# A change to a kernel

A Trainium2 kernel in Tile for eight cores. Each change is traced through the code before it is run; then its result is given, and at the end why.

## The inputs

From the reference program:

~~~python
kernel_name = 'mk_seq_postln_d1_jaxref_r4_3b8f8a'
~~~

The reference program's inputs, by name, type and shape, before any split over the cores:

~~~text
L0_attn_hidden_states: bfloat16 [8, 512, 512]
L0_attn_in_proj_w: bfloat16 [2048, 512]
L0_attn_conv_w: bfloat16 [1024, 4]
L0_attn_conv_b: bfloat16 [1024]
L0_attn_x_proj_w: bfloat16 [64, 1024]
L0_attn_dt_proj_w: bfloat16 [1024, 32]
L0_attn_dt_proj_b: bfloat16 [1024]
L0_attn_A_log: bfloat16 [1024, 16]
L0_attn_D: bfloat16 [1024]
L0_attn_out_proj_w: bfloat16 [512, 1024]
L0_ffn_gate_w: bfloat16 [8, 512]
L0_ffn_expert_w: bfloat16 [8, 512, 512]
L0_ffn_expert_b: bfloat16 [8, 512]
~~~

## The kernel

This version passes the check below.

~~~python
from concourse import mybir
import concourse.bass as bass
F32 = mybir.dt.float32
BF = mybir.dt.bfloat16
FH = mybir.dt.float16
AF = mybir.ActivationFunctionType
ALU = mybir.AluOpType
AX = ("core_a", "core_b", "hbm")
T = 128
NCH = 4
M = 8
NS = 16
NG = NCH * M * 4
NPE = 8
def input_shard_spec():
    return {
        "L0_attn_hidden_states": (AX, None, None),
        "L0_ffn_expert_w": (AX, None, None),
        "L0_attn_out_proj_w": (None, AX),
    }
def kernel(tc, ins, outs):
    nc = tc.nc
    PS = bass.MemoryType.PSUM
    g = {k.split("_", 2)[2] if k.startswith("L0_attn") or k.startswith("L0_ffn") else k: v for k, v in ins.items()}
    hid, w_in, conv_w, conv_b = g["hidden_states"], g["in_proj_w"], g["conv_w"], g["conv_b"]
    w_x, w_dt, b_dt, A_log, D_, w_o = g["x_proj_w"], g["dt_proj_w"], g["dt_proj_b"], g["A_log"], g["D"], g["out_proj_w"]
    gate_w, ew, eb = g["gate_w"], g["expert_w"], g["expert_b"]
    out = outs[0]
    groups = [list(range(8))]
    from contextlib import ExitStack
    with ExitStack() as st:
        pool = lambda name, bufs, **k: st.enter_context(tc.tile_pool(name=name, bufs=bufs, **k))
        cst = pool("cst", 1)
        stg = pool("stg", 2)
        wk = pool("wk", 2)
        wk1 = pool("wk1", 1)
        wk3 = pool("wk3", 3)
        dr = pool("dr", 2, space=bass.MemoryType.DRAM)
        pA = pool("pA", 1, space=PS)
        pB = pool("pB", 2, space=PS)
        pY = pool("pY", 1, space=PS)
        pM = pool("pM", 4, space=PS)
        st.enter_context(tc.manual_schedule(engines=None))
        x_sb = cst.tile([128, NCH, 512], BF, name="x_sb")
        ident = cst.tile([128, 128], BF, name="ident")
        identh = cst.tile([128, 128], FH, name="identh")
        ones = cst.tile([128, T], BF, name="ones")
        cw16 = cst.tile([128, M, 5], BF, name="cw16")
        cw = cst.tile([128, M, 5], F32, name="cw")
        smallw = wk.tile([128, 2048], BF, name="h")
        xpn = smallw[:, 0:1024]
        dtn = smallw[:, 1024:2048].rearrange("p (m k) -> p m k", m=M)
        al = cst.tile([128, M, NS], BF, name="al")
        A32 = cst.tile([128, M, NS], F32, name="A32")
        D16 = cst.tile([128, M], BF, name="D16")
        gwn = wk3.tile([128, 512], BF, name="te")
        ebp = cst.tile([128, 512], BF, name="ebp")
        bias1 = cst.tile([128, 1], F32, name="bias1")
        g16 = cst.tile([128, 128], BF, name="g16")
        wT = cst.tile([128, 4, 2048], BF, name="wT")
        wall = cst.tile([128, 8, 5, 512], BF, name="wall")
        Dw = cst.tile([128, M, 5, 128], BF, name="Dw")
        DA = cst.tile([128, M, NPE, 128], BF, name="DA")
        DD = cst.tile([128, M, 128], BF, name="DD")
        xpT = cst.tile([128, M, 128], BF, name="xpT")
        dtT = cst.tile([128, 1024], BF, name="dtT")
        gwT = cst.tile([128, 4, 128], BF, name="gwT")
        hl = cst.tile([128, M, NS], BF, name="hl")
        NDA = 8
        dAb = [cst.tile([128, 4, T], F32, name=f"dA{i}") for i in range(NDA)]
        py4 = pY.tile([128, 4, T], F32, name="py4")
        wxs = stg.tile([128, 8, 512], BF, name="stg")
        wzs = stg.tile([128, 8, 512], BF, name="stg")
        nc.sync.dma_start(out=x_sb[:, 0, :], in_=hid[0, 0:128, :])
        def ld_wx(i):
            nc.sync.dma_start(out=wxs[:, 2 * i:2 * i + 2, :], in_=w_in[256 * i:256 * i + 256, :].rearrange("(m p) k -> p m k", p=128))
        for i in range(4):
            ld_wx(i)
        nc.scalar.dma_start(out=cw16[:, :, 0:4], in_=conv_w[:, :].rearrange("(m p) k -> p m k", p=128))
        nc.scalar.dma_start(out=cw16[:, :, 4:5], in_=conv_b[:].rearrange("(m p o) -> p m o", p=128, o=1))
        nc.scalar.dma_start(out=al[:], in_=A_log[:, :].rearrange("(m p) n -> p m n", p=128))
        nc.gpsimd.memset(ident[:], 1.0)
        nc.gpsimd.affine_select(out=ident[:], in_=ident[:], pattern=[[-1, 128]], compare_op=ALU.is_equal, fill=0.0, base=0, channel_multiplier=1)
        nc.gpsimd.memset(bias1[:], 1.0)
        nc.gpsimd.affine_select(out=bias1[:], in_=bias1[:], pattern=[[0, 1]], compare_op=ALU.is_equal, fill=0.0, base=-32, channel_multiplier=1)
        nc.vector.memset(smallw[:], 0.0)
        nc.vector.memset(ones[:], 1.0)
        nc.vector.memset(gwn[:], 0.0)
        nc.vector.memset(ebp[:], 0.0)
        nc.vector.memset(g16[:], 0.0)
        for i in range(NDA):
            nc.vector.memset(dAb[i][:, :, 0:1], 0.0)
        nc.sync.dma_start(out=xpn[0:32, :], in_=w_x[0:32, :])
        nc.sync.dma_start(out=xpn[64:80, :], in_=w_x[48:64, :])
        nc.sync.dma_start(out=xpn[96:112, :], in_=w_x[32:48, :])
        nc.sync.dma_start(out=dtn[:, :, 0:32], in_=w_dt[:, :].rearrange("(m p) k -> p m k", p=128))
        nc.sync.dma_start(out=dtn[:, :, 32:33], in_=b_dt[:].rearrange("(m p o) -> p m o", p=128, o=1))
        for i in range(2):
            nc.sync.dma_start(out=wzs[:, 4 * i:4 * i + 4, :], in_=w_in[1024 + 512 * i:1536 + 512 * i, :].rearrange("(m p) k -> p m k", p=128))
        nc.sync.dma_start(out=D16[:], in_=D_[:].rearrange("(m p) -> p m", p=128))
        nc.sync.dma_start(out=x_sb[:, 1:4, :], in_=hid[0, 128:512, :].rearrange("(c p) k -> p c k", p=128))
        nc.sync.dma_start(out=gwn[0:8, :], in_=gate_w[:, :])
        alt = [0]
        def pmt(dt=F32, shape=(4, 128)):
            if wide[0]:
                alt[0] = (alt[0] + 1) % 7
                p, nm = [(pM, "pm"), (pB, "pb"), (pM, "pm"), (pA, "pa"), (pM, "pm"), (pB, "pb"), (pM, "pm")][alt[0]]
                return p.tile([128, *shape], dt, name=nm)
            return pM.tile([128, *shape], dt, name="pm")
        wide = [True]
        def acopy(d, s):
            nc.scalar.copy(d, s)
        def vcopy(d, s):
            nc.vector.tensor_copy(d, s)
        def transpose4(dst, srcs, ev, dt=BF):
            p = pmt(dt)
            for j, s in enumerate(srcs):
                nc.tensor.transpose(p[:, j, :], s, (ident if dt == BF else identh)[:])
            ev(dst, p[:])
        def load_exp_ln(sid=6):
            nc.scalar.add_instruction(mybir.InstLoadActFuncSet(name=nc.get_next_instruction_name(), act_func_set_id=sid, engine=mybir.EngineType.Activation))
        def prep_w(half, m, ev):
            src = wzs if half else wxs
            mm = half * 8 + m
            transpose4(wT[:, :, mm * 128:(mm + 1) * 128], [src[:, m, kt * 128:(kt + 1) * 128] for kt in range(4)], ev)
        def prep_Dw(hf):
            for m, k in [(m, k) for m in range(hf * 4, hf * 4 + 4) for k in range(4)] + [(m, 4) for m in range(hf * 4, hf * 4 + 4)]:
                if True:
                    nc.vector.tensor_scalar(out=Dw[:, m, k, :], in0=ident[:], scalar1=cw[:, m, k:k + 1], scalar2=None, op0=ALU.mult)
        def prep_Dw_p(hf):
            sl = slice(hf * 4, hf * 4 + 4)
            nc.gpsimd.tensor_tensor(out=Dw[:, sl], in0=ident[:].unsqueeze(1).unsqueeze(1).to_broadcast([128, 4, 5, 128]),
                                    in1=cw16[:, sl].unsqueeze(3).to_broadcast([128, 4, 5, 128]), op=ALU.mult)
        def prep_xpT(hf, ev):
            transpose4(xpT[:, hf * 4:hf * 4 + 4, :], [xpn[:, (hf * 4 + j) * 128:(hf * 4 + j + 1) * 128] for j in range(4)], ev)
        def prep_dtT(hf, ev):
            transpose4(dtT[:, hf * 512:(hf + 1) * 512].rearrange("p (j d) -> p j d", j=4), [dtn[:, hf * 4 + j, :] for j in range(4)], ev)
        def prep_DA_v(m):
            for i in range(NPE):
                n = i + 4 * (i // 4)
                nc.vector.tensor_scalar(out=DA[:, m, i, :], in0=ident[:], scalar1=A32[:, m, n:n + 1], scalar2=None, op0=ALU.mult)
        def prep_DA_p(m):
            for i in range(2):
                nc.gpsimd.tensor_tensor(out=DA[:, m, 4 * i:4 * i + 4, :], in0=ident[:].unsqueeze(1).to_broadcast([128, 4, 128]),
                                        in1=A32[:, m, 8 * i:8 * i + 4].unsqueeze(2).to_broadcast([128, 4, 128]), op=ALU.mult)
        def prep_DD():
            nc.gpsimd.tensor_tensor(out=DD[:], in0=ident[:].unsqueeze(1).to_broadcast([128, M, 128]),
                                    in1=D16[:].unsqueeze(2).to_broadcast([128, M, 128]), op=ALU.mult)
        own = {}
        def own_load():
            own["n"] = stg.tile([128, 8, 512], BF, name="stg")
            nc.sync.dma_start(out=own["n"][:, 0:4, :], in_=ew[0].rearrange("(a p) k -> p a k", p=128))
            nc.sync.dma_start(out=own["n"][:, 4, :].rearrange("p (a k) -> p a k", a=4), in_=w_o[:, :].rearrange("(a p) k -> p a k", p=128))
            nc.sync.dma_start(out=ebp[0:8, :], in_=eb[:, :])
            own["t"] = stg.tile([128, 8, 512], BF, name="stg")
        def own_T(i):
            n, t = own["n"], own["t"]
            if i < 4:
                srcs = [n[:, a, i * 128:(i + 1) * 128] for a in range(4)]
            else:
                srcs = [n[:, 4, a * 128:(a + 1) * 128] for a in range(4)]
            transpose4(t[:, i, :].rearrange("p (a o) -> p a o", a=4), srcs, acopy)
        def own_send():
            with tc.collective(replica_groups=groups, shared_outs=[wall[:]], sems=1) as cc:
                (recv,) = cc.sems
                inc = cc.remote_dma_broadcast_einops(wall[:], own["t"][:, 0:5, :], remote_sem=recv, repeat="R p a f -> S p R a f")
                cc.wait_inc(recv, inc, acquire=[wall[:]])
        def prep_gate():
            transpose4(gwT[:], [gwn[:, kt * 128:(kt + 1) * 128] for kt in range(4)], acopy)
        S = [dict() for _ in range(NCH)]
        def pro_xT(c):
            s = S[c]
            s["xT"] = wk1.tile([128, 4, T], BF, name="xT")
            transpose4(s["xT"][:], [x_sb[:, c, kt * 128:(kt + 1) * 128] for kt in range(4)], acopy)
            s["xin"] = wk.tile([128, M, 3 + T], FH, name="xin")
            if c == 0:
                nc.gpsimd.memset(s["xin"][:, :, 0:3], 0.0)
            else:
                nc.gpsimd.tensor_copy(s["xin"][:, :, 0:3], S[c - 1]["xin"][:, :, T:T + 3])
        def mm_w(c, p, j, m):
            for kt in range(4):
                nc.tensor.matmul(p[:, j, :], wT[:, kt, m * 128:(m + 1) * 128], S[c]["xT"][:, kt, :], start=(kt == 0), stop=(kt == 3))
        def pro_in(c, i, ev=acopy):
            s = S[c]
            if i % 2 == 0:
                s["pin"] = pmt()
            p = s["pin"]
            for j in (2 * (i % 2), 2 * (i % 2) + 1):
                mm_w(c, p, j, (i // 2) * 4 + j)
            if i % 2:
                hf = i // 2
                ev(s["xin"][:, hf * 4:hf * 4 + 4, 3:3 + T], p[:])
        def pro_conv(c, i):
            s = S[c]
            if i % 2 == 0:
                s["pc", i // 2] = pmt()
            p = s["pc", i // 2]
            for j in (2 * (i % 2), 2 * (i % 2) + 1):
                m = (i // 2) * 4 + j
                for k in range(4):
                    nc.tensor.matmul(p[:, j, :], Dw[:, m, k, :], s["xin"][:, m, k:k + T], start=(k == 0), stop=False)
                nc.tensor.matmul(p[:, j, :], Dw[:, m, 4, :], ones[:], start=False, stop=True)
        def pro_z(c, i):
            s = S[c]
            if i % 2 == 0:
                s["pz", i // 2] = pmt()
            for j in (2 * (i % 2), 2 * (i % 2) + 1):
                mm_w(c, s["pz", i // 2], j, 8 + (i // 2) * 4 + j)
            if i == 0:
                s["sz"] = wk.tile([128, M, T], FH, name="sz")
            if i % 2:
                hf = i // 2
                acopy(s["sz"][:, hf * 4:hf * 4 + 4, :], s["pz", hf][:])
        def silu_x(c, hf):
            s = S[c]
            if hf == 0:
                s["xc"] = wk.tile([128, M, T], FH, name="xc")
            nc.scalar.activation(s["xc"][:, hf * 4:hf * 4 + 4, :], s["pc", hf][:], AF.Silu)
        def silu_z(c):
            sz = S[c]["sz"]
            nc.scalar.activation(sz[:], sz[:], AF.Silu)
        def pro_silu(c):
            silu_x(c, 0)
            silu_x(c, 1)
            silu_z(c)
            load_exp_ln()
        def pro_xp(c):
            s = S[c]
            xc = s["xc"]
            p = pmt(F32, (512,))
            for m in range(M):
                nc.tensor.matmul(p[:, 0:T], xpT[:, m, :], xc[:, m, :], start=(m == 0), stop=(m == M - 1))
            for m in range(M):
                nc.tensor.matmul(p[:, T:T + NS], xc[:, m, :], xpT[:, m, 96:112], start=(m == 0), stop=(m == M - 1))
            s["dtC"] = wk.tile([128, T], BF, name="dtC")
            s["BT"] = wk.tile([128, NS], F32, name="BT")
            if c == 0:
                nc.vector.tensor_scalar(out=s["dtC"][:], in0=p[:, 0:T], scalar1=bias1[:], scalar2=None, op0=ALU.add)
                nc.vector.tensor_copy(s["BT"][:], p[:, T:T + NS])
            else:
                nc.scalar.activation(s["dtC"][:], p[:, 0:T], AF.Identity, bias=bias1[:])
                nc.scalar.copy(s["BT"][:], p[:, T:T + NS])
            cd = dr.tile([NS, T], BF, name="cd")
            nc.sync.dma_start(out=cd[:], in_=s["dtC"][64:80, :])
            s["Cb"] = wk.tile([128, NS, T], BF, name="Cb")
            nc.sync.dma_start(out=s["Cb"][:], in_=cd[:].partition_broadcast(128))
        def pro_Bd(c, q):
            s = S[c]
            if q == 0:
                s["Bd"] = wk.tile([128, NS, T], BF, name="Bd")
            if c == 0:
                for n in range(4 * q, 4 * q + 4):
                    nc.vector.tensor_scalar(out=s["Bd"][:, n, :], in0=ident[:], scalar1=s["BT"][:, n:n + 1], scalar2=None, op0=ALU.mult)
            else:
                nc.gpsimd.tensor_tensor(out=s["Bd"][:, 4 * q:4 * q + 4, :], in0=ident[:].unsqueeze(1).to_broadcast([128, 4, 128]),
                                        in1=s["BT"][:, 4 * q:4 * q + 4].unsqueeze(2).to_broadcast([128, 4, 128]), op=ALU.mult)
        def pro_dt(c, hf):
            s = S[c]
            if hf == 0:
                s["dl"] = wk.tile([128, M, T], BF, name="dl")
            p = pmt()
            for j in range(4):
                m = hf * 4 + j
                nc.tensor.matmul(p[:, j, :], dtT[:, m * 128:(m + 1) * 128], s["dtC"][:], start=True, stop=True)
            a = wk.tile([128, 4, T], F32, name="spa")
            nc.scalar.activation(a[:], p[:], AF.Abs)
            nc.scalar.activation(a[:], a[:], AF.Exp, scale=-1.0)
            nc.scalar.activation(a[:], a[:], AF.Ln, bias=1.0)
            s["spp", hf] = (p, a)
        def pro_sp(c, hf):
            s = S[c]
            p, a = s["spp", hf]
            sl = slice(hf * 4, hf * 4 + 4)
            nc.vector.scalar_tensor_tensor(out=s["dl"][:, sl, :], in0=p[:], scalar=0.0, in1=a[:], op0=ALU.max, op1=ALU.add)
            u = wk.tile([128, 4, T], BF, name="u")
            nc.vector.tensor_tensor(out=u[:], in0=s["dl"][:, sl, :], in1=s["xc"][:, sl, :], op=ALU.mult)
            s["u", hf] = u
        def pro_u(c, hf):
            s = S[c]
            if hf == 0:
                s["uT"] = wk.tile([128, 1024], BF, name="uT")
            transpose4(s["uT"][:, hf * 512:(hf + 1) * 512].rearrange("p (j d) -> p j d", j=4), [s["u", hf][:, j, :] for j in range(4)], acopy)
        def pro_da0(c):
            s = S[c]
            e = wk1.tile([128, M, NS], F32, name="e0")
            nc.gpsimd.tensor_tensor(out=e[:], in0=A32[:], in1=s["dl"][:, :, 0:1].to_broadcast([128, M, NS]), op=ALU.mult)
            s["da0"] = wk1.tile([128, M, NS], F32, name="da0")
            nc.scalar.activation(s["da0"][:], e[:], AF.Exp)
        gt = {}
        def on_pe(G):
            return G % 2 == 0
        def g_pa(G):
            c, m, q = G // 32, (G // 4) % 8, G % 4
            s = S[c]
            pa = pA.tile([128, 4, T], F32, name="pa")
            for j in range(4):
                nc.tensor.matmul(pa[:, j, :], DA[:, m, 2 * q + j, :], s["dl"][:, m, :], start=True, stop=True)
            s["pa", m, q] = pa
        def g_exp(G):
            c, m, q = G // 32, (G // 4) % 8, G % 4
            dA = dAb[G % NDA]
            if on_pe(G):
                nc.scalar.activation(dA[:, :, 1:], S[c]["pa", m, q][:, :, 1:], AF.Exp)
            else:
                for j in range(4):
                    n = 4 * q + j
                    nc.scalar.activation(dA[:, j, 1:], S[c]["dl"][:, m, 1:], AF.Exp, scale=A32[:, m, n:n + 1])
        def g_pb(G):
            c, m, q = G // 32, (G // 4) % 8, G % 4
            s = S[c]
            pb = pB.tile([128, 4, T], F32, name="pb")
            nc.tensor.matmul(pb[:].rearrange("p a t -> p (a t)"), s["uT"][:, m * 128:(m + 1) * 128],
                             s["Bd"][:, 4 * q:4 * q + 4, :].rearrange("p a t -> p (a t)"), start=True, stop=(c == 0))
            if c > 0:
                nc.tensor.matmul(pb[:, :, 0], ident[:], gt[c, m][:, 4 * q:4 * q + 4], start=False, stop=True)
            s["pb", m, q] = pb
        def g_gt(c, m):
            if 0 < c < NCH:
                gt[c, m] = wk3.tile([128, NS], BF, name="gt")
                nc.gpsimd.tensor_tensor(out=gt[c, m][:], in0=S[c]["da0"][:, m, :], in1=hl[:, m, :], op=ALU.mult)
        def g_scan(G):
            c, m, q = G // 32, (G // 4) % 8, G % 4
            s = S[c]
            if q == 0:
                s["h", m] = wk.tile([128, NS, T], BF, name="h")
            nc.vector.tensor_tensor_scan(s["h", m][:, 4 * q:4 * q + 4, :].rearrange("p a t -> p (a t)"),
                                         dAb[G % NDA][:].rearrange("p a t -> p (a t)"), s["pb", m, q][:].rearrange("p a t -> p (a t)"),
                                         0.0, ALU.mult, ALU.add)
        def g_prod(G):
            c, m, q = G // 32, (G // 4) % 8, G % 4
            s = S[c]
            h = s["h", m]
            pr = wk3.tile([128, 8, T], BF, name="pr")
            k = 4 * (q - 1)
            eng = nc.vector if G == NG - 1 else nc.gpsimd
            eng.tensor_tensor(out=pr[:], in0=h[:, k:k + 8, :], in1=s["Cb"][:, k:k + 8, :], op=ALU.mult)
            s["pr", m, q] = pr
            if q == 3 and c + 1 < NCH:
                nc.gpsimd.tensor_copy(hl[:, m, :], h[:, :, T - 1])
        def g_py(G, half):
            c, m, q = G // 32, (G // 4) % 8, G % 4
            s = S[c]
            py = py4[:, m % 4, :]
            if q == 1 and half == 0:
                nc.tensor.matmul(py, DD[:, m, :], s["xc"][:, m, :], start=True, stop=False)
            for j in range(4 * half, 4 * half + 4):
                nc.tensor.matmul(py, ident[:], s["pr", m, q][:, j, :], start=False, stop=(q == 3 and j == 7))
        def g_gate(c, m):
            s = S[c]
            if m == 0:
                s["yg"] = wk.tile([128, M, T], BF, name="yg")
            nc.vector.tensor_tensor(out=s["yg"][:, m, :], in0=py4[:, m % 4, :], in1=s["sz"][:, m, :], op=ALU.mult)
        def ln_stats(src, eps=1e-5):
            st6 = wk1.tile([128, 6], F32, name="st6")
            mv = wk1.tile([128, 2], F32, name="mv")
            rs = wk.tile([128, 2], F32, name="rs")
            ve = wk.tile([128, 2], F32, name="ve")
            nc.vector.bn_stats(st6[:], src)
            nc.vector.bn_aggr(mv[:], st6[:])
            nc.vector.tensor_scalar(out=ve[:, 0:1], in0=mv[:, 1:2], scalar1=eps, scalar2=None, op0=ALU.add)
            nc.vector.tensor_scalar(out=ve[:, 1:2], in0=mv[:, 0:1], scalar1=-1.0, scalar2=None, op0=ALU.mult)
            nc.scalar.activation(rs[:, 0:1], ve[:, 0:1], AF.Ln)
            nc.scalar.activation(rs[:, 0:1], rs[:, 0:1], AF.Exp, scale=-0.5)
            nc.scalar.activation(rs[:, 1:2], ve[:, 1:2], AF.Copy, scale=rs[:, 0:1])
            return rs
        def ln_apply(dst, src, rs):
            nc.scalar.activation(dst, src, AF.Identity, bias=rs[:, 1:2], scale=rs[:, 0:1])
        def epi_out(c, i):
            s = S[c]
            if i == 0:
                s["po"] = pmt(F32, (512,))
                nc.tensor.matmul(s["po"][:], ident[:], x_sb[:, c, :], start=True, stop=False)
            for m in ((0, 1), (2, 3, 4), (5, 6, 7))[i]:
                nc.tensor.matmul(s["po"][:], s["yg"][:, m, :], wall[:, m, 4, :], start=False, stop=(m == M - 1))
        def epi_ln1(c):
            s = S[c]
            s["rs1"] = ln_stats(s["po"][:])
            s["x1"] = wk1.tile([128, 512], FH, name="x1")
            ln_apply(s["x1"][:], s["po"][:], s["rs1"])
        def epi_x1T(c):
            s = S[c]
            s["x1T"] = wk1.tile([128, 4, T], FH, name="x1T")
            transpose4(s["x1T"][:], [s["x1"][:, kt * 128:(kt + 1) * 128] for kt in range(4)], acopy, FH)
        def epi_gate1(c):
            s = S[c]
            p = pmt(F32, (512,))
            for kt in range(4):
                nc.tensor.matmul(p[:, 0:8], s["x1T"][:, kt, :], gwT[:, kt, 0:8], start=(kt == 0), stop=(kt == 3))
            lg = wk1.tile([128, 8], F32, name="lg")
            nc.vector.tensor_copy(lg[:], p[:, 0:8])
            t8 = wk1.tile([128, 8], F32, name="t8")
            nc.vector.max(t8[:], lg[:])
            nm = wk1.tile([128, 1], F32, name="nm")
            nc.vector.tensor_scalar(out=nm[:], in0=t8[:, 0:1], scalar1=-1.0, scalar2=None, op0=ALU.mult)
            e8 = wk1.tile([128, 8], F32, name="e8")
            nc.scalar.activation(e8[:], lg[:], AF.Exp, bias=nm[:])
            s["gate"] = (lg, t8, e8)
        def epi_gate2(c):
            s = S[c]
            lg, t8, e8 = s["gate"]
            ge = wk.tile([128, 8], F32, name="ge")
            sm = wk1.tile([128, 1], F32, name="sm")
            nc.vector.scalar_tensor_tensor(out=ge[:], in0=lg[:], scalar=t8[:, 1:2], in1=e8[:], op0=ALU.is_ge, op1=ALU.mult, accum_out=sm[:])
            nc.vector.reciprocal(sm[:], sm[:])
            nc.vector.tensor_scalar(out=ge[:], in0=ge[:], scalar1=sm[:], scalar2=None, op0=ALU.mult)
            s["ge"] = ge
            nc.vector.tensor_copy(g16[:, 0:8], ge[:])
        def epi_gate3(c):
            s = S[c]
            pt = pmt(BF)
            nc.tensor.transpose(pt[:, 0, :], g16[:], ident[:])
            s["gT"] = wk1.tile([128, 128], BF, name="gT")
            nc.scalar.copy(s["gT"][:], pt[:, 0, :])
        def epi_moe_mm(c, e):
            s = S[c]
            p = pmt(F32, (512,))
            for kt in range(4):
                nc.tensor.matmul(p[:], s["x1T"][:, kt, :], wall[:, e, kt, :], start=(kt == 0), stop=(kt == 3))
            s["pe", e] = p
        def epi_moe_ev(c, e):
            s = S[c]
            if e in DVE_E:
                if e == 1:
                    s["acc"] = wk1.tile([128, 512], FH, name="acc")
                nc.vector.scalar_tensor_tensor(out=s["acc"][:], in0=s["pe", e][:], scalar=s["ge"][:, e:e + 1],
                                               in1=(s["x1"] if e == 1 else s["acc"])[:], op0=ALU.mult, op1=ALU.add)
            else:
                te = wk3.tile([128, 512], BF, name="te")
                nc.scalar.activation(te[:], s["pe", e][:], AF.Copy, scale=s["ge"][:, e:e + 1])
                s["te", e] = te
        def epi_moe_pf(c):
            s = S[c]
            s["pf"] = pmt(F32, (512,))
            nc.tensor.matmul(s["pf"][:], s["gT"][:], ebp[:], start=True, stop=False)
        def epi_moe_acc(c, e):
            s = S[c]
            if e == 7:
                nc.tensor.matmul(s["pf"][:], identh[:], s["acc"][:], start=False, stop=True)
            elif e not in DVE_E:
                nc.tensor.matmul(s["pf"][:], ident[:], s["te", e][:], start=False, stop=False)
        def epi_fin(c):
            s = S[c]
            rs = ln_stats(s["pf"][:])
            s["res"] = wk1.tile([128, 512], BF, name="res")
            ln_apply(s["res"][:], s["pf"][:], rs)
        def epi_send(c):
            s = S[c]
            ev = stg.tile([128, 8, 512], BF, name="stg")
            with tc.collective(replica_groups=groups, shared_outs=[ev[:]], sems=1) as cc:
                (recv,) = cc.sems
                inc = cc.remote_dma_broadcast_einops(ev[:], s["res"][:], remote_sem=recv, repeat="R p f -> S p R f")
                cc.wait_inc(recv, inc, acquire=[ev[:]])
            s["ev"] = ev
        def epi_store(c):
            nc.sync.dma_start(out=out[:, c * 128:(c + 1) * 128, :].rearrange("r p f -> p r f"), in_=S[c]["ev"][:])
        def U(cost, gap, f, *a, act=0.0, ps=0, need=0):
            def run():
                f(*a)
            run.act, run.ps, run.need = act, ps, max(need, ps)
            return (cost, gap, run)
        EPACE = [0.0, 13000.0, 13000.0]
        def two(i):
            return dict(ps=1 if i % 2 == 0 else -1, act=0.43 if i % 2 else 0.0)
        def pro_phase1(c):
            L = [U(264, 0, pro_xT, c, act=0.43, need=1)]
            L += [U(528, 2 if i == 0 else 0, pro_in, c, i, **two(i)) for i in range(4)]
            L += [U(528, 0, pro_z, c, i, **two(i)) for i in range(4)]
            L += [U(660, 0, pro_conv, c, i, ps=1 - i % 2) for i in range(4)]
            return L
        def pro_phase2(c):
            A = [U(1100, 2, pro_xp, c, act=0.3, need=1), U(264, 2, pro_dt, c, 0, act=1.4, ps=1), U(264, 0, pro_dt, c, 1, act=1.4, ps=1),
                 U(0, 3, pro_sp, c, 0, ps=-1), U(0, 1, pro_sp, c, 1, ps=-1), U(0, 0, pro_da0, c, act=0.2)]
            B = [U(0, 0, pro_Bd, c, 0), U(264, 1, pro_u, c, 0, act=0.43, need=1), U(0, 0, pro_Bd, c, 1), U(264, 0, pro_u, c, 1, act=0.43, need=1),
                 U(0, 0, pro_Bd, c, 2), U(0, 0, pro_Bd, c, 3)]
            return A, B
        def weave(A, B):
            out_ = []
            na, nb = len(A), len(B)
            ib = 0
            for ia, a in enumerate(A):
                out_.append(a)
                while ib * na < (ia + 1) * nb and ib < nb:
                    out_.append(B[ib])
                    ib += 1
            return out_ + B[ib:]
        def epi_units(c):
            def ev(e):
                return U(0, 1, epi_moe_ev, c, e, act=0.0 if e in DVE_E else 0.52, ps=-1)
            def mm(e):
                return U(1060, 0, epi_moe_mm, c, e, ps=1)
            L = [U(800, 0, epi_out, c, 0, ps=1), U(800, 0, epi_out, c, 1), U(800, 0, epi_out, c, 2), U(0, 1, epi_ln1, c, act=0.95, ps=-1),
                 U(264, 3, epi_x1T, c, act=0.43, need=1), mm(0)[:1] + (2,) + mm(0)[2:], U(100, 0, epi_gate1, c, act=0.2, need=1), mm(1),
                 U(0, 1, epi_gate2, c), U(60, 1, epi_gate3, c, act=0.15, need=1), U(264, 1, epi_moe_pf, c, ps=1)]
            for e in range(8):
                L.append(ev(e))
                if e + 2 < 8:
                    L.append(mm(e + 2))
                if e > 0 and (e - 1) not in DVE_E:
                    L.append(U(264, 0, epi_moe_acc, c, e - 1))
            L += [U(264, 1, epi_moe_acc, c, 7), U(0, 1, epi_fin, c, act=0.95, ps=-1), U(0, 2, epi_send, c), U(0, 5, epi_store, c)]
            return L
        def pro_list(c):
            L = []
            if c == 0:
                L += [U(264, 0, pro_dt, 0, 1, act=1.4, ps=1), U(0, 2, pro_sp, 0, 1, ps=-1), U(264, 1, pro_u, 0, 1, act=0.43, need=1)]
                for m in range(8):
                    L.append(U(264, 0, prep_w, 1, m, acopy, act=0.43, need=1))
                L += [U(528, 1 if i == 0 else 0, pro_z, 0, i, **two(i)) for i in range(4)]
                L.append(U(0, "hole3", lambda: [silu_z(0), load_exp_ln()]))
                L.append(U(0, 0, own_load))
            if c + 1 == NCH:
                return L
            P1 = pro_phase1(c + 1)
            A, B = pro_phase2(c + 1)
            if c > 0:
                P1 = P1[:5] + [U(0, "s8", lambda: None)] + P1[5:]
            L += P1 + [U(0, "hole4", pro_silu, c + 1, ps=-2)]
            L += A + (B if c > 0 else weave(B, [U(264, 0, own_T, i, act=0.43, need=1) for i in range(5)] + [U(264, 0, prep_gate, act=0.43, need=1)] + [U(0, 0, own_send)]))
            return L
        DVE_E = (1, 4, 7)
        ASC = 0.72
        load_exp_ln()
        pro_xT(0)
        nc.vector.tensor_copy(cw[:, :, 0:4], cw16[:, :, 0:4])
        for m in range(4):
            prep_w(0, m, acopy if m != 3 else vcopy)
            if m == 0:
                for mm, k in [(mm, k) for mm in range(4) for k in range(4)]:
                    nc.vector.tensor_scalar(out=Dw[:, mm, k, :], in0=ident[:], scalar1=cw[:, mm, k:k + 1], scalar2=None, op0=ALU.mult)
        prep_Dw_p(1)
        pro_in(0, 0)
        for m in range(4, 6):
            prep_w(0, m, vcopy if m == 4 else acopy)
        pro_in(0, 1)
        nc.vector.tensor_copy(cw[:, :, 4:5], cw16[:, :, 4:5])
        for mm in range(4):
            nc.vector.tensor_scalar(out=Dw[:, mm, 4, :], in0=ident[:], scalar1=cw[:, mm, 4:5], scalar2=None, op0=ALU.mult)
        nc.scalar.activation(A32[:], al[:], AF.Exp)
        load_exp_ln(18)
        for m in range(6, 8):
            prep_w(0, m, vcopy)
        nc.vector.tensor_scalar(out=A32[:], in0=A32[:], scalar1=-1.0, scalar2=None, op0=ALU.mult)
        for m in range(2, 4):
            prep_DA_p(m)
        prep_DD()
        pro_in(0, 2)
        pro_conv(0, 0)
        pro_in(0, 3, vcopy)
        pro_conv(0, 1)
        silu_x(0, 0)
        prep_xpT(0, vcopy)
        prep_xpT(1, vcopy)
        pro_conv(0, 2)
        pro_conv(0, 3)
        silu_x(0, 1)
        load_exp_ln()
        prep_dtT(0, vcopy)
        prep_dtT(1, vcopy)
        prep_DA_v(0)
        pro_xp(0)
        pro_dt(0, 0)
        for q in range(4):
            pro_Bd(0, q)
        pro_sp(0, 0)
        g_pa(0)
        pro_u(0, 0)
        prep_DA_v(1)
        for m in range(4, 8):
            prep_DA_p(m)
        nc.gpsimd.tensor_copy(identh[:], ident[:])
        wide[0] = False
        LE = NDA - 2
        npa = 0
        exp_done = {-1: 0.0, -2: 0.0}
        act_free = 0.0
        for n in range(2):
            g_exp(n)
            exp_done[n] = 0.0
            npa += 1
        g_pb(0)
        PYL = 4
        pq, eq = [], []
        psum = [0]
        state = {"p": [0.0, 0.0, 9], "e": [0.0, 0.0, 9]}
        def pop(q, key, limit, here, k, force):
            nonlocal act_free
            stt = state[key]
            used = 0.0
            while q:
                cost, gap, f = q[0]
                hole = 0
                if gap == "s8":
                    if k < 6:
                        break
                elif isinstance(gap, str):
                    hole = int(gap[4:])
                elif stt[2] < gap and not force:
                    break
                if psum[0] + f.need > 4:
                    break
                if cost and not force and (stt[0] + cost / 2 > limit or (here + used and here + used + cost > 1500)):
                    break
                q.pop(0)
                f()
                act_free = max(act_free, G) + ASC * (hole + f.act)
                psum[0] += f.ps
                stt[0] += cost
                used += cost
                stt[2] = 0
            return used
        for G in range(NG + PYL + 3):
            k = G % 32
            c = G // 32
            if k == 0 and G < NG:
                assert not pq, len(pq)
                pq = pro_list(c)
                state["p"] = [0.0, sum(u[0] for u in pq), 9]
            if k == 6 and 0 < c < NCH:
                eq += epi_units(c - 1)
                state["e"][1] += sum(u[0] for u in epi_units(c - 1))
            P = G - PYL - 2
            if P >= 0 and P % 4 == 3:
                g_gate(P // 32, (P // 4) % 8)
            if G + 1 < NG:
                g_pb(G + 1)
            emitted = 0
            while npa < NG and npa <= G + LE and emitted < 2:
                if on_pe(npa):
                    if exp_done.get(npa - 2, 0.0) > G + 0.5 and npa > G + 1:
                        break
                    g_pa(npa)
                g_exp(npa)
                act_free = max(act_free, G) + ASC * (0.45 if on_pe(npa) else 1.1)
                exp_done[npa] = act_free
                npa += 1
                emitted += 1
            if G < NG:
                g_scan(G)
                if G % 4 == 2 and G + 6 < NG and G >= 26:
                    g_gt((G + 6) // 32, ((G + 6) // 4) % 8)
                if G % 2 == 1:
                    g_prod(G)
            for half in range(2):
                P = G - PYL - half
                if P >= 0 and P % 2 == 1 and P < NG:
                    g_py(P, half)
            if G >= NG:
                for key in state:
                    state[key][2] += 1
                pop(eq, "e", 1e9, 0.0, 31, False)
                continue
            for key in state:
                state[key][2] += 1
            PEND = 22.0
            here = pop(pq, "p", state["p"][1] * (k + 1) / PEND, 0.0, k, k >= 28)
            if eq:
                if c < NCH - 1:
                    lim = EPACE[c] * (k - 5) / 26.0 + sum(EPACE[1:c])
                else:
                    lim = sum(EPACE) + (state["e"][1] - sum(EPACE)) * (k + 1) / 26.0
                pop(eq, "e", lim, here, k, False)
            if k == 31:
                print("DBG", c, len(eq), state["e"])
        c = NCH - 1
        def filler(n):
            while eq and n > 0:
                u = eq.pop(0)
                u[2]()
                n -= max(u[0], 1)
        for i in range(3):
            epi_out(c, i)
        epi_ln1(c)
        filler(4000)
        epi_x1T(c)
        filler(1000)
        epi_moe_mm(c, 0)
        epi_gate1(c)
        filler(1e9)
        wide[0] = True
        epi_gate2(c)
        epi_moe_mm(c, 1)
        epi_gate3(c)
        epi_moe_pf(c)
        for e in range(8):
            epi_moe_ev(c, e)
            if e + 2 < 8:
                epi_moe_mm(c, e + 2)
            if e > 0 and (e - 1) not in DVE_E:
                epi_moe_acc(c, e - 1)
        epi_moe_acc(c, 7)
        epi_fin(c)
        epi_send(c)
        epi_store(c)
~~~

## The check

Each version is built for the chip and then run in the instruction-level simulator with its race detector on. The run must end, and the outputs must be finite and agree with the reference within bounds. A version can fail by a data race, a semaphore race, a deadlock, NaN or inf, wrong values, a read of memory that it has not written, or a refusal by the build. The simulator fills memory that was never written with NaN and refuses most reads of bytes that still belong to an earlier tile. Tile gives a tile its slot at its first write; tiles of one tag take their slots in the order in which the code first writes them, while other ready work may be reordered; a deadlock over slots is found when the kernel is built.

## Change 1, to the kernel above

~~~diff
--- before.py
+++ after.py
@@ -47,7 +47,7 @@
         ones = cst.tile([128, T], BF, name="ones")
         cw16 = cst.tile([128, M, 5], BF, name="cw16")
         cw = cst.tile([128, M, 5], F32, name="cw")
-        smallw = wk.tile([128, 2048], BF, name="h")
+        smallw = wk3.tile([128, 2048], BF, name="h")
         xpn = smallw[:, 0:1024]
         dtn = smallw[:, 1024:2048].rearrange("p (m k) -> p m k", m=M)
         al = cst.tile([128, M, NS], BF, name="al")
@@ -159,7 +159,7 @@
                 srcs = [n[:, a, i * 128:(i + 1) * 128] for a in range(4)]
             else:
                 srcs = [n[:, 4, a * 128:(a + 1) * 128] for a in range(4)]
-            transpose4(t[:, i, :].rearrange("p (a o) -> p a o", a=4), srcs, acopy)
+            transpose4(t[:, i, :].rearrange("p (a o) -> p a o", a=4), srcs, vcopy)
         def own_send():
             with tc.collective(replica_groups=groups, shared_outs=[wall[:]], sems=1) as cc:
                 (recv,) = cc.sems
@@ -170,7 +170,7 @@
         S = [dict() for _ in range(NCH)]
         def pro_xT(c):
             s = S[c]
-            s["xT"] = wk1.tile([128, 4, T], BF, name="xT")
+            s["xT"] = wk.tile([128, 4, T], BF, name="xT")
             transpose4(s["xT"][:], [x_sb[:, c, kt * 128:(kt + 1) * 128] for kt in range(4)], acopy)
             s["xin"] = wk.tile([128, M, 3 + T], FH, name="xin")
             if c == 0:
@@ -322,7 +322,7 @@
             c, m, q = G // 32, (G // 4) % 8, G % 4
             s = S[c]
             if q == 0:
-                s["h", m] = wk.tile([128, NS, T], BF, name="h")
+                s["h", m] = wk3.tile([128, NS, T], BF, name="h")
             nc.vector.tensor_tensor_scan(s["h", m][:, 4 * q:4 * q + 4, :].rearrange("p a t -> p (a t)"),
                                          dAb[G % NDA][:].rearrange("p a t -> p (a t)"), s["pb", m, q][:].rearrange("p a t -> p (a t)"),
                                          0.0, ALU.mult, ALU.add)
@@ -428,10 +428,10 @@
                 te = wk3.tile([128, 512], BF, name="te")
                 nc.scalar.activation(te[:], s["pe", e][:], AF.Copy, scale=s["ge"][:, e:e + 1])
                 s["te", e] = te
-        def epi_moe_pf(c):
+        def epi_moe_pf(c, alone=False):
             s = S[c]
             s["pf"] = pmt(F32, (512,))
-            nc.tensor.matmul(s["pf"][:], s["gT"][:], ebp[:], start=True, stop=False)
+            nc.tensor.matmul(s["pf"][:], s["gT"][:], ebp[:], start=True, stop=alone)
         def epi_moe_acc(c, e):
             s = S[c]
             if e == 7:
@@ -456,6 +456,7 @@
         def U(cost, gap, f, *a, act=0.0, ps=0, need=0):
             def run():
                 f(*a)
+            run.nm = getattr(f, '__name__', '') + str(a)
             run.act, run.ps, run.need = act, ps, max(need, ps)
             return (cost, gap, run)
         EPACE = [0.0, 13000.0, 13000.0]
@@ -469,7 +470,7 @@
             return L
         def pro_phase2(c):
             A = [U(1100, 2, pro_xp, c, act=0.3, need=1), U(264, 2, pro_dt, c, 0, act=1.4, ps=1), U(264, 0, pro_dt, c, 1, act=1.4, ps=1),
-                 U(0, 3, pro_sp, c, 0, ps=-1), U(0, 1, pro_sp, c, 1, ps=-1), U(0, 0, pro_da0, c, act=0.2)]
+                 U(0, 3, pro_sp, c, 0, ps=-1), U(0, 0, pro_sp, c, 1, ps=-1), U(0, 0, pro_da0, c, act=0.2)]
             B = [U(0, 0, pro_Bd, c, 0), U(264, 1, pro_u, c, 0, act=0.43, need=1), U(0, 0, pro_Bd, c, 1), U(264, 0, pro_u, c, 1, act=0.43, need=1),
                  U(0, 0, pro_Bd, c, 2), U(0, 0, pro_Bd, c, 3)]
             return A, B
@@ -501,24 +502,26 @@
             return L
         def pro_list(c):
             L = []
+            P1 = pro_phase1(c + 1) if c + 1 < NCH else []
             if c == 0:
-                L += [U(264, 0, pro_dt, 0, 1, act=1.4, ps=1), U(0, 2, pro_sp, 0, 1, ps=-1), U(264, 1, pro_u, 0, 1, act=0.43, need=1)]
-                for m in range(8):
-                    L.append(U(264, 0, prep_w, 1, m, acopy, act=0.43, need=1))
-                L += [U(528, 1 if i == 0 else 0, pro_z, 0, i, **two(i)) for i in range(4)]
-                L.append(U(0, "hole3", lambda: [silu_z(0), load_exp_ln()]))
+                pw = [U(264, 0, prep_w, 1, m, vcopy, need=1) for m in range(8)]
+                L += [U(264, 0, pro_dt, 0, 1, act=1.4, ps=1), P1.pop(0)] + pw[0:3] + [U(0, 1, pro_sp, 0, 1, ps=-1), U(264, 1, pro_u, 0, 1, act=0.43, need=1)]
+                L += pw[3:]
+                L += [U(528, 1 if i == 0 else 0, pro_z, 0, i, **two(i)) for i in range(4)] + P1[0:4]
+                P1 = P1[4:]
+                L.append(U(0, "hole3", lambda: [silu_z(0), load_exp_ln(), S[0].update(zdone=True)]))
                 L.append(U(0, 0, own_load))
             if c + 1 == NCH:
                 return L
-            P1 = pro_phase1(c + 1)
             A, B = pro_phase2(c + 1)
             if c > 0:
                 P1 = P1[:5] + [U(0, "s8", lambda: None)] + P1[5:]
             L += P1 + [U(0, "hole4", pro_silu, c + 1, ps=-2)]
-            L += A + (B if c > 0 else weave(B, [U(264, 0, own_T, i, act=0.43, need=1) for i in range(5)] + [U(264, 0, prep_gate, act=0.43, need=1)] + [U(0, 0, own_send)]))
+            L += A + (B if c > 0 else weave(B, [U(264, 0, own_T, i, need=1) for i in range(5)] + [U(264, 0, prep_gate, act=0.43, need=1)] + [U(0, 0, own_send)]))
             return L
         DVE_E = (1, 4, 7)
         ASC = 0.72
+        DBG = True
         load_exp_ln()
         pro_xT(0)
         nc.vector.tensor_copy(cw[:, :, 0:4], cw16[:, :, 0:4])
@@ -579,9 +582,9 @@
             npa += 1
         g_pb(0)
         PYL = 4
-        pq, eq = [], []
+        pq, eq, gates = [], [], []
         psum = [0]
-        state = {"p": [0.0, 0.0, 9], "e": [0.0, 0.0, 9]}
+        state = {"p": [0.0, 0.0, 9, 0.0], "e": [0.0, 0.0, 9, 0.0]}
         def pop(q, key, limit, here, k, force):
             nonlocal act_free
             stt = state[key]
@@ -594,19 +597,30 @@
                         break
                 elif isinstance(gap, str):
                     hole = int(gap[4:])
-                elif stt[2] < gap and not force:
-                    break
+                    if npa - G < 5 and not force:
+                        break
+                elif not force:
+                    if stt[2] < min(gap, 1) or (gap and G < stt[3] - 0.3):
+                        break
+                    if f.act >= 0.9 and npa - G < 4:
+                        break
                 if psum[0] + f.need > 4:
                     break
                 if cost and not force and (stt[0] + cost / 2 > limit or (here + used and here + used + cost > 1500)):
                     break
                 q.pop(0)
                 f()
+                if DBG:
+                    print('DBG', key, G // 32, k, npa - G, round(act_free - G, 2), f.nm, psum[0])
                 act_free = max(act_free, G) + ASC * (hole + f.act)
                 psum[0] += f.ps
                 stt[0] += cost
                 used += cost
                 stt[2] = 0
+                if hole or f.act:
+                    stt[3] = act_free
+                elif gap:
+                    stt[3] = 0.0
             return used
         for G in range(NG + PYL + 3):
             k = G % 32
@@ -614,13 +628,15 @@
             if k == 0 and G < NG:
                 assert not pq, len(pq)
                 pq = pro_list(c)
-                state["p"] = [0.0, sum(u[0] for u in pq), 9]
+                state["p"] = [0.0, sum(u[0] for u in pq), 9, 0.0]
             if k == 6 and 0 < c < NCH:
                 eq += epi_units(c - 1)
                 state["e"][1] += sum(u[0] for u in epi_units(c - 1))
             P = G - PYL - 2
             if P >= 0 and P % 4 == 3:
-                g_gate(P // 32, (P // 4) % 8)
+                gates.append((P // 32, (P // 4) % 8))
+            while gates and (gates[0][0] > 0 or S[0].get("zdone")):
+                g_gate(*gates.pop(0))
             if G + 1 < NG:
                 g_pb(G + 1)
             emitted = 0
@@ -636,8 +652,8 @@
                 emitted += 1
             if G < NG:
                 g_scan(G)
-                if G % 4 == 2 and G + 6 < NG and G >= 26:
-                    g_gt((G + 6) // 32, ((G + 6) // 4) % 8)
+                if G % 4 == 3 and G + 5 < NG and G >= 27:
+                    g_gt((G + 5) // 32, ((G + 5) // 4) % 8)
                 if G % 2 == 1:
                     g_prod(G)
             for half in range(2):
@@ -651,7 +667,7 @@
                 continue
             for key in state:
                 state[key][2] += 1
-            PEND = 22.0
+            PEND = 20.0
             here = pop(pq, "p", state["p"][1] * (k + 1) / PEND, 0.0, k, k >= 28)
             if eq:
                 if c < NCH - 1:
@@ -673,21 +689,22 @@
         filler(4000)
         epi_x1T(c)
         filler(1000)
-        epi_moe_mm(c, 0)
+        wide[0] = True
         epi_gate1(c)
         filler(1e9)
-        wide[0] = True
+        for e in range(3):
+            epi_moe_mm(c, e)
         epi_gate2(c)
-        epi_moe_mm(c, 1)
         epi_gate3(c)
-        epi_moe_pf(c)
+        epi_moe_pf(c, True)
+        s = S[c]
+        acc = wk.tile([128, 512], F32, name="spa")
+        nc.vector.tensor_tensor(out=acc[:], in0=s["pf"][:], in1=s["x1"][:], op=ALU.add)
         for e in range(8):
-            epi_moe_ev(c, e)
-            if e + 2 < 8:
-                epi_moe_mm(c, e + 2)
-            if e > 0 and (e - 1) not in DVE_E:
-                epi_moe_acc(c, e - 1)
-        epi_moe_acc(c, 7)
+            if e + 3 < 8:
+                epi_moe_mm(c, e + 3)
+            nc.vector.scalar_tensor_tensor(out=acc[:], in0=s["pe", e][:], scalar=s["ge"][:, e:e + 1], in1=acc[:], op0=ALU.mult, op1=ALU.add)
+        s["pf"] = acc
         epi_fin(c)
         epi_send(c)
         epi_store(c)
~~~

### Trace

1. The hunks in diff order.
- `smallw` and `s["h", m]` move from `wk` (2 slots) to `wk3` (3 slots), tag "h".
- `own_T` evicts with `vcopy`.
- `xT` goes from 1 slot to 2.
- `epi_moe_pf` gains `alone`. `U` gains `run.nm`.
- The gap of `pro_sp(c,1)` becomes 0.
- `pro_list(0)` hoists `pro_xT(1)` and `pro_in(1,*)`, evicts `prep_w(1,*)` on DVE, and sets `zdone`.
- `pop` has new gap, lead and `stt[3]` rules. `gates` defers `g_gate`. `g_gt` moves one G later. `PEND` is 20.
- The tail goes wide earlier and accumulates the experts in an fp32 SBUF tile, tag "spa".

2. Space. h gains 4096 bytes and xT 1024.
- cst: small tiles 7200 (x_sb, identities, ones, cw16, cw, al, A32, D16, ebp, bias1, g16), wT 16384, wall 40960, Dw 10240, DA 16384, DD, xpT and dtT 6144, gwT 1024, hl 256, dA 16384; about 114976.
- stg: 16384.
- wk without h: about 50100 (xin 4192, Cb 8192, Bd 8192, seven 4096 pairs sz/xc/dl/spa/uT/yg and xT+u, and the small ones).
- wk1: about 5600.
- wk3: 3072 + 96 + 6144 + 12288 = 21600.

The sum is near 208660, against about 208 KiB. It fits with about 4 KiB to spare. PSUM stays at 1+2+1+4 = 8 banks.

3. Tag "h". Both users name `wk3`, so `smallw` holds one of three slots. `prep_xpT` and `prep_dtT` read it before the main loop, so `h(0,2)` can take that slot. Closed.

4. Tag "xT". `pro_xT(1)` now precedes `pro_z(0)`, which still reads `S[0]["xT"]`. With one slot this would be a cycle; with two, `xT(1)` has its own and `xT(2)` comes after `pro_z(0)`. `xin(1)` copies columns 128..130 of `xin(0)`, written in the prologue.

5. Does the deferred gate read an overwritten `py4` slice? `py4[:, m % 4, :]` for m=0 is restarted by m=4 at P=17, half 0, so at G=21. `zdone` must therefore be popped by G=20, since gates flush at the top of G=21. The c=0 cost is 15620, so the limit is 781(k+1). Hand run:
- G=0: npa reaches 4. `pro_dt(0,1)` passes (lead 4), then xT and pw0; act_free 2.43.
- G=1: pw1, pw2. G=3: `pro_sp`. G=4: `pro_u`, pw3..pw6. G=5: pw7.
- G=6, 7: z0..z3, cost 5016, stt[3] 8.94.
- G=8: `pro_in(1,0)` waits, 8 < 8.64. G=9: in0, in1. G=10: in2, in3, cost 7128.
- The hole3 unit sees npa-G = 17-10 = 7 and runs at G=10.

Gates flush at G=11, ten steps before the overwrite. Closed with margin.

6. Could a bank restart inside `py4` hurt? The Trainium skill's PSUM page says a `first_mm` matmul clears bits over the bank but not data. m ends at G=4m+8 and m+1 starts at G=4m+9, so no two sums are open, and finished slices keep their data for the later gate.

7. Are `dl(1)`, `da0(1)`, `uT(1)` and `Bd(1)` emitted in time? Otherwise a key is missing or an unwritten tile is read.
- G=11, 12: z(1). G=13, 14: conv; `pro_silu(1)` at G=14 with lead 6; act_free 18.57.
- G=19: `pro_xp`. G=21: both `pro_dt`, act_free 25.26. At G=22 npa stops at 29, and at 30 during G=24, 25 because exp_done[28] is 25.6.
- G=25: 25 ≥ 24.96, so both `pro_sp`, `pro_da0`, Bd0, own_T0, own_T1.
- G=26: npa reaches 32. G=27: `g_gt(1,0)` finds `da0`; `g_pa(32)` finds `dl`. The `u` units run at G=27, and at G=28 force empties the list. `g_pb(32)` is emitted at G=31.

Slipping `pro_sp` to G=26 would still precede both readers. Closed; `assert not pq` holds at G=32.

8. Middle chunk, c=1: cost 9284, limit 464(k+1). xT at G=32, in3 at G=36, "s8" released at G=38, z3 at G=41, conv3 and `pro_silu(2)` at G=46. `pro_xp` follows near G=49, `pro_dt` near G=52, `pro_sp` near G=55. `g_pa(64)` cannot come before G=58. The epilogue holds at most pf plus two pe banks (3). With `pro_dt(c,0)` that is 4, so `pro_dt(c,1)` may wait until an `ev` frees one; the expert pace of 500 per G against 1060 per matmul leaves such gaps. Not fully simulated; a margin of a few G remains.

9. Does `pro_dt(0,1)`'s bank, held across xT and pw0..pw2, starve "pm"? At most two banks are live. Slots come from the free ones, as the long-held `pf` already requires, so the later pw tiles reuse freed banks.

10. `g_gt` at G=27+4m serves `g_pb` emitted at G=31+4m. Its `hl[:, m]` was written by the previous chunk's `g_prod` and is rewritten only at G=35+4m or later. Order in the code is kept.

11. Tail, chunk 2 leftovers. For c=3 `pq` is empty, so `eq` advances up to 1500 per G from k=6. From G=125 the lead rule blocks `epi_fin` (act 0.95, npa=128), but `filler` calls units directly and drains them. `epi_ln1(3)` takes the single `x1` slot; the last `x1(2)` reader, `epi_moe_ev(2,1)`, is well past by then.

12. Tail, wide PSUM. The allocation order after the filler is pe0, pe1, pe2, pt, pf, pe3..pe7. pt ends at the gT copy and pf at the `acc` add, before pe3. pe0 is consumed before pe4 is written, so at most four pe tiles live. "pa" recurs every 7 allocations; "pb" three times only over a span of 7; pe0 to pe3 span 5. No slot cycle. A `pf(2)` allocated inside the filler is followed by only six allocations, also below 7.

13. Tail values. `pf` is a closed group (`stop=True`) of the gate-weighted bias. `acc` = pf + x1, then each of the eight `pe*ge` terms once, in fp32. The residual enters once, as before. Each DVE op has one PSUM tensor input (`pf` or `pe`), with x1 or acc in SBUF, which the PSUM page allows. In-place `acc` has identical input and output patterns. `ln_stats` and `ln_apply` then read the 512-wide fp32 tile, and "spa" has 2048-byte slots, matching `[128, 512]` F32. `ge` is written by `epi_gate2` before the loop.

14. New names. `run.nm` exists on every `U` unit, lambdas included. `own_T` evicts on DVE from bf16 PSUM to bf16 SBUF; the broadcast still comes after all five in the woven list. `S[0].update(zdone=True)` is a plain dictionary write.

15. The riskiest access is the late gate on `py4`, closed by the hole3 unit running at G=10 against a bound of G=20. The space sum also closes. What remains is the c=1 and c=2 scheduler dynamics, followed only roughly. The forecast is a pass.

Verdict before the run: it passes the check (chance of passing: 86 in 100).

### Result

The version passed the check.

## Why change 1 passed

A near version deadlocked:

~~~text
concourse.bass_interp.DeadlockException: Deadlock detected!
Tile pa_558 (needed by I-559, InstMatmult from kernel.py::297) is waiting for a slot of tag 'pa' (without tag= or offset=, a tile's tag is its name) of pool 'pA' (bufs=1); all of that tag's slots are held by pa_528.
Tile xT_511 (needed by I-517, InstTensorCopy from kernel.py::112) is waiting for a slot of tag 'xT' (without tag= or offset=, a tile's tag is its name) of pool 'wk1' (bufs=1); all of that tag's slots are held by xT_195.
If the tiles on a line above must be live at the same time, raise bufs= for their tag or give some of them another tag.
[cut]
~~~

From that version to this one:

~~~diff
--- before.py
+++ after.py
@@ -171,5 +171,5 @@
         def pro_xT(c):
             s = S[c]
-            s["xT"] = wk1.tile([128, 4, T], BF, name="xT")
+            s["xT"] = wk.tile([128, 4, T], BF, name="xT")
             transpose4(s["xT"][:], [x_sb[:, c, kt * 128:(kt + 1) * 128] for kt in range(4)], acopy)
             s["xin"] = wk.tile([128, M, 3 + T], FH, name="xin")
@@ -510,5 +510,5 @@
                 L += [U(528, 1 if i == 0 else 0, pro_z, 0, i, **two(i)) for i in range(4)] + P1[0:4]
                 P1 = P1[4:]
-                L.append(U(0, "hole3", lambda: [silu_z(0), load_exp_ln()]))
+                L.append(U(0, "hole3", lambda: [silu_z(0), load_exp_ln(), S[0].update(zdone=True)]))
                 L.append(U(0, 0, own_load))
             if c + 1 == NCH:
@@ -583,5 +583,5 @@
         g_pb(0)
         PYL = 4
-        pq, eq = [], []
+        pq, eq, gates = [], [], []
         psum = [0]
         state = {"p": [0.0, 0.0, 9, 0.0], "e": [0.0, 0.0, 9, 0.0]}
@@ -635,5 +635,7 @@
             P = G - PYL - 2
             if P >= 0 and P % 4 == 3:
-                g_gate(P // 32, (P // 4) % 8)
+                gates.append((P // 32, (P // 4) % 8))
+            while gates and (gates[0][0] > 0 or S[0].get("zdone")):
+                g_gate(*gates.pop(0))
             if G + 1 < NG:
                 g_pb(G + 1)
~~~

The change hoists `P1.pop(0)`, which is `pro_xT(1)`, ahead of `pro_z(0)`. `mm_w` in `pro_z(0)` still reads `S[0]["xT"]`, so both xT tiles must live at once.

With xT in `wk1` (one slot), the copy filling `xT(1)` waits for the last reader of `xT(0)`. That reader, a matmul of `pro_z(0)`, comes later in the PE's order, behind matmuls of `g_pa`; the copy itself (`acopy`) sits in ScalarE's order ahead of later `g_exp` calls. The near version's message shows this: xT_511 waits for the only slot, held by xT_195. The line `s["xT"] = wk.tile([128, 4, T], BF, name="xT")` gives two slots and breaks the wait. The rule, from the message, is that tiles live together need as many slots of their tag.

The pa line in the message is the other half of the cycle. `pa_558`, for a `g_pa` matmul that the PE meets before `pro_z(0)`, waits for the only pa slot; `pa_528` frees it only after its `g_exp`, which ScalarE reaches after the blocked copy.

The gate was the second risk. `g_gate` reads `s["sz"]`, which must first be written by `pro_z(0)` and put through `silu_z(0)`. The old code called it at a fixed G. `gates` and `zdone` hold it until the hole3 unit has run. The message does not name this part, so its effect alone is not run.

On a chip. No chip run of this version is shown, and a pass in the simulator leaves that open.

The trace in hindsight. The forecast was right. Step 4 decided it: one slot "would be a cycle; with two, `xT(1)` has its own", which the near version's message confirms.

Step 2 holds: xT does gain 1024 bytes, from one 1024-byte slot to two. Its total was a rounded sum, and the pass settles that the space suffices.

Step 5 tested only the late bound on `py4`; the early bound, `sz` written before `g_gate`, it left unstated, though its G=10 and G=11 satisfy it.

Step 8 was left "Not fully simulated" and step 9 leaned on the old code; the pass settles both for the simulator.

To carry over. When work for the next chunk is hoisted ahead of the current chunk's last readers, count the live tiles of each tag against its slots, and check that every consumer called at a fixed step still follows its producer.
